# A change to a kernel

A Trainium2 kernel in raw Bass for eight cores. Each change is traced through the code before it is run; then its result is given, and at the end why.

## The inputs

From the reference program:

~~~python
kernel_name = 'mk_seq_preln_d1_jaxref_1024_e77b6c'
~~~

The reference program's inputs, by name, type and shape, before any split over the cores:

~~~text
L0_attn_x: float32 [8, 4096, 1024]
L0_attn_norm_weight: float32 [1024]
L0_attn_w_qkv: float32 [384, 1024]
L0_attn_temperature: float32 [8, 1, 1]
L0_attn_w_out: float32 [1024, 128]
L0_ffn_W_Q: float32 [1024, 1024]
L0_ffn_W_K: float32 [1024, 1024]
L0_ffn_W_O: float32 [1024, 1024]
L0_ffn_W_inv: float32 [1024, 1024]
L0_ffn_V_fwd: float32 [8, 1024, 64]
L0_ffn_W_fwd: float32 [8, 1024, 64]
L0_ffn_U_fwd: float32 [8, 1024, 64]
L0_ffn_b_fwd: float32 [8, 1024]
L0_ffn_V_inv: float32 [8, 1024, 64]
L0_ffn_W_inv_exp: float32 [8, 1024, 64]
L0_ffn_U_inv: float32 [8, 1024, 64]
L0_ffn_b_inv: float32 [8, 1024]
L0_ffn_router_w1: float32 [1024, 1024]
L0_ffn_router_b1: float32 [1024]
L0_ffn_router_w2: float32 [8, 1024]
L0_ffn_router_b2: float32 [8]
L0_ffn_alpha_bi: float32 []
L0_ffn_expert_bias: float32 [8]
~~~

## The kernel

This version passes the check below. Parts that the changes do not touch are left out, as marked.

~~~python
import numpy as np
import concourse.bass as bass
import concourse.mybir as mybir
from concourse.bass_utils import run_bass_kernel_spmd
F32 = mybir.dt.float32
BF16 = mybir.dt.bfloat16
AF = mybir.ActivationFunctionType
ALU = mybir.AluOpType
AX = mybir.AxisListType
D = 1024
T = 4096
NCH = 8
HEADS = 8
KEXP = 8
KR = 512
TILE = 512
NT = T // TILE
EPS_LN = 1e-5
EPS_RMS = 1e-6
def _pack_cm(m):
    r, c = m.shape
    return np.ascontiguousarray(
        m.reshape(r // 128, 128, c).transpose(1, 0, 2).reshape(128, -1))
def _pack_halves(m):
    p = _pack_cm(m).reshape(128, NCH, 2, 512)
    return np.ascontiguousarray(p.transpose(0, 2, 1, 3).reshape(128, -1))
def _tiles(xb):
    return np.ascontiguousarray(
        xb.reshape(NT, TILE, NCH, 128).transpose(0, 3, 2, 1).reshape(NT * 128, NCH * TILE))
def _host_prep(inp):
# ... lines 31 to 58 left out
    for name, key in (("r2b", "router_b2"), ("eb", "expert_bias")):
        col = np.zeros((128, 1), dtype=np.float32)
        col.reshape(4, 32)[:, 0:16] = np.tile(g["L0_ffn_" + key].reshape(8), 2)
# ... lines 62 to 66 left out
    al[:, 8:16] = alpha
    w["alpha16"] = al.reshape(128, 1)
    w["ident"] = np.eye(128, dtype=np.float32)
    mask = np.full((128, 128), -30000.0, dtype=np.float32)
    for h in range(HEADS):
        mask[16 * h:16 * h + 16, 16 * h:16 * h + 16] = 0.0
    w["mask"] = mask
    token = 128 * np.arange(4)[:, None, None] + 32 * np.arange(4)[None, None, :] + np.arange(32)[None, :, None]
    nv = 1.0 / (TILE * np.arange(NT)[None, None, :, None] + token[:, :, None, :] + 1.0)
    w["nvinv"] = np.repeat(nv.reshape(128, NT * 4, 1), 2, axis=2).reshape(128, -1).astype(np.float32)
    return xs, w
FOLD = {"UO": 0, "hF": 16, "M": 32, "vF": 48, "hI": 56, "vI": 72, "C": 80, "BF": 88, "BI": 96, "end": 104}
def _pieces():
    order = []
    for t in range(NT):
        order += [("x", t, 0), ("x", t, 1)]
    for q in (0, 2):
        order += [("U", q), ("U", q + 1), ("WOT", q), ("WOT", q + 1)]
    order += [("R1T", q) for q in range(2)]
    order += [("WQ", q) for q in range(4)]
    order += [("R1T", q) for q in range(2, 4)]
    return {p: i for i, p in enumerate(order)}
PIECE = _pieces()
def rch(ap_, c, w=TILE):
    return ap_[:, c * w:(c + 1) * w]
PROJ_AT = [(), (0,), (1, 2), (), (3,), (4, 5), (6, 7), ()]
def _vorder():
    order = []
    for s in range(NT):
        for k in range(NCH):
            if s + 1 < NT:
                order += [(s + 1, "proj", p) for p in PROJ_AT[k]]
        if s >= 1:
            order += [(s - 1, "out", k) for k in range(NCH)]
        for k in range(NCH):
            order += [(s, "yw", k), (s, "xv", k)]
    order += [(NT - 1, "out", k) for k in range(4)]
    return {g: i for i, g in enumerate(order)}
VSLOT = _vorder()
SQ_ALL = 3
END_BANKS = (0, 1, 2, 7)
def vslot(s, what, k):
    return VSLOT[(s, what, k)]
def build_program():
    nc = bass.Bass("TRN2", target_bir_lowering=False)
    dx = nc.dram_tensor("xT", [NT * 128, NCH * TILE], F32, kind="ExternalInput").ap()
    dout = nc.dram_tensor("outT", [NT * 128, NCH * TILE], F32, kind="ExternalOutput").ap()
    dwts = nc.dram_tensor("wts_by_expert", [NT, 32, TILE], BF16).ap()
    dw = {}
    for name, shape in [
        ("wqkvT", [128, NCH * 384]), ("woutT", [128, 1024]),
        ("WQ", [128, NCH * D]), ("WK", [128, NCH * D]), ("WIN", [128, NCH * D]),
        ("WINT", [128, NCH * D]), ("R1T", [128, NCH * D]), ("WOT", [128, NCH * D]),
        ("U", [128, NCH * D]), ("bT", [128, NCH * 32]), ("R2", [128, 2 * NCH * 32]),
        ("Vf", [128, NCH * KR]), ("Wf", [128, NCH * KR]),
        ("Vix", [128, NCH * KR]), ("Wiy", [128, NCH * KR]),
        ("gamma", [128, 8]), ("r1b", [128, 8]), ("temp", [128, 1]),
        ("r2b", [128, 1]), ("eb", [128, 1]), ("alpha", [128, 1]), ("alpha16", [128, 1]),
        ("ident", [128, 128]), ("mask", [128, 128]), ("nvinv", [128, NT * 8]),
    ]:
        dw[name] = nc.dram_tensor(name, shape, F32, kind="ExternalInput").ap()
    def sb(name, shape, dtype):
        return nc.alloc_sbuf_tensor(name, shape, dtype).ap()
    AhF = sb("AhF", [128, NCH * D], BF16)
    AhI = sb("AhI", [128, NCH * D], BF16)
    AvFI = sb("AvFI", [128, 2 * NCH * KR], BF16)
    AvF, AvI = AvFI[:, 0:NCH * KR], AvFI[:, NCH * KR:2 * NCH * KR]
    R1Tb = nc.alloc_sbuf_tensor("R1Tb", [128, NCH * D], BF16)
    Bfi = R1Tb.ap()
    R1Tb = R1Tb.ap()
    BF, BI = Bfi[:, 0:NCH * KR], Bfi[:, NCH * KR:2 * NCH * KR]
    UO = sb("UO", [128, NCH * D], BF16)
# ... lines 139 to 143 left out
    m2b = sb("m2b", [128, TILE], F32)
    varb = sb("varb", [128, TILE], F32)
    ssb0 = sb("ssb0", [128, TILE], F32)
# ... lines 147 to 149 left out
    nvinvS = sb("nvinvS", [128, NT * 8], F32)
    negid = sb("negid", [128, 128], BF16)
    invd = sb("invd", [128, 128], BF16)
# ... lines 153 to 156 left out
    epsB = sb("epsB", [128, 1], F32)
    maskS = sb("maskS", [128, 128], F32)
# ... lines 159 to 163 left out
    r2bS = sb("r2bS", [128, 1], F32)
    ebS = sb("ebS", [128, 1], F32)
    bias2 = sb("bias2", [128, 1], F32)
    alphaS = sb("alphaS", [128, 1], F32)
    alpha16 = sb("alpha16S", [128, 1], F32)
    nqk = sb("nqk", [128, 2 * NT], F32)
    sqn = sb("sqn", [128, 2], F32)
    rqk = sb("rqk", [128, 2], F32)
    sclq = sb("sclq", [128, 1], F32)
    smx1 = sb("smx1", [128, 1], F32)
    smx2 = sb("smx2", [128, 1], F32)
    carry = sb("carry", [128, NCH], F32)
    smxM = sb("smxM", [128, 8], F32)
    sumM = sb("sumM", [128, 8], F32)
    smxQ = sb("smxQ", [128, 8], F32)
    wts = sb("wts", [128, 128], BF16)
    wtsT = sb("wtsT", [128, 128], BF16)
    lgsb = sb("lgsb", [128, 128], F32)
    lgT = sb("lgT", [128, 128], F32)
    SBUF_TOP = 229344
    base = (nc._sbuf_addr_for_side("left") + 31) // 32 * 32
    KB = 1024
    def at(name, shape, dtype, off):
        size = int(np.prod(shape[1:])) * mybir.dt.size(dtype)
        assert base + off + size <= SBUF_TOP, (name, base + off + size - SBUF_TOP)
        return nc.alloc_sbuf_tensor_at(name, shape, dtype, offset=base + off).ap()
# ... lines 190 to 213 left out
    Ab = at("Ab", [128, 128], BF16, 53 * KB)
    ybuf = [at("ybuf0", [128, NCH * TILE], F32, 64 * KB),
            at("ybuf1", [128, NCH * TILE], F32, 0),
            at("ybuf2", [128, NCH * TILE], F32, 16 * KB)]
    cumS = at("cumS", [128, NCH * TILE], F32, 32 * KB)
    P2 = at("P2", [128, NCH * TILE], BF16, 48 * KB)
    yn = [at("yn0", [128, NCH * TILE], BF16, 88 * KB), at("yn1", [128, NCH * TILE], BF16, 56 * KB)]
    hsb = [at(f"hsb{i}", [128, TILE], BF16, (80 + i if i < 6 else 94 + i) * KB) for i in range(8)]
    accM = at("accM", [128, TILE], F32, 86 * KB)
    hiM = at("hiM", [128, TILE], BF16, 96 * KB)
    loM = at("loM", [128, TILE], BF16, 97 * KB)
    hiS = at("hiS", [128, TILE], BF16, 98 * KB)
    loS = at("loS", [128, TILE], BF16, 99 * KB)
    bank = [nc.alloc_psum_tensor(f"pb{i}", [128, 512], F32).ap() for i in range(8)]
    bank16 = [x.bitcast(BF16) for x in bank]
    names = (
        "ld_wqkv0", "ld_wqkv1", "ld_gamma", "ld_temp", "ld_mask", "ld_identf", "ld_r1b", "ld_r2b", "ld_eb",
        "ld_alpha", "ld_alpha16", "ld_nvinv", "ld_identb", "ld_wout", "ld_R2", "ld_bT",
        "ld_WINT", "ld_Vf", "ld_Vix", "ld_WIN", "ld_Wiy",
        "ld_WK", "ld_Wf", "st_in0", "st_in1", "st_in2", "st_in3", "st_in4", "st_in5", "st_cast", "y_in0", "y_in1", "y_in2", "out_st",
        "consts", "wq_gv", "wq_ga", "wq_mean", "wq_c", "a_msq", "a_sq", "a_sqv", "a_m2", "a_var", "a_ln", "a_s",
        "a_qkv", "a_ev", "a_tr", "a_trs", "a_gram", "a_nsq",
        "eth", "n_sum", "n_sqrt", "n_max", "n_rec", "n_scl", "t_rk", "rk_row", "t_col", "colsb",
        "s_scale", "s_mask", "s_max", "s_exp", "s_sum", "s_rec", "s_A", "t_wat", "wat",
        "t_bO", "bO", "bias2", "fold_mm", "fold_a", "fold_v", "proj0", "res0",
        "sq", "sumM", "sumS", "hiM", "hiS", "splitM", "splitS", "negm", "msq", "negm_sb", "m2",
        "var", "ln", "rstd", "cen", "norm", "h_mm", "gelu", "lg_mm", "lg_ev", "lt", "smax", "ssub", "sexp",
        "ssum", "srec", "snv", "wprod", "wts", "w_out", "wfm", "w_in", "wmul", "e_mm", "e_ev", "v_mm", "v_ev", "carry",
    )
    S = {n: nc.alloc_semaphore(n) for n in names}
    def tensor_program(e):
        def cast(*piece):
            e.wait_ge(S["st_cast"], PIECE[piece] + 1)
        def a_stats(t, h):
            b = t % 2
            if t >= 2 and h == 0:
# ... lines 250 to 260 left out
        def a_qkv(t, oc, h):
            g = 3 * t + oc
            cast("x", t, h)
            if g >= 4 and h == 0:
                e.wait_ge(S["a_ev"], g - 3)
            for c in range(4 * h, 4 * h + 4):
                if g == 0:
                    e.wait_ge(S["wq_c"], c + 1)
                i = e.matmul(bank[2 + g % 4], wqc[:, c * 384 + oc * 128:c * 384 + (oc + 1) * 128],
                             rch(x16[t % 3], c), start=(c == 0), stop=(c == NCH - 1))
            if h == 1:
                i.then_inc(S["a_qkv"], 1)
        def a_transpose(t):
            e.wait_ge(S["a_ev"], 3 * t + 2)
            if t >= 1:
                e.wait_ge(S["a_trs"], t)
            for k in range(4):
                e.transpose(bank16[6][:, k * 256:k * 256 + 128],
                            qk[t % 2][:, k * 128:(k + 1) * 128], identb)
                i = e.transpose(bank16[6][:, k * 256 + 128:k * 256 + 256],
                                qk[t % 2][:, TILE + k * 128:TILE + (k + 1) * 128], identb)
            i.then_inc(S["a_tr"], 1)
        def a_gram(t):
            e.wait_ge(S["a_trs"], t + 1)
            for k in range(4):
                i = e.matmul(bank[7][:, 0:128], trs[t % 2][:, k * 256:k * 256 + 128],
                             trs[t % 2][:, k * 256 + 128:k * 256 + 256],
                             start=(t == 0 and k == 0), stop=(t == NT - 1 and k == 3))
            i.then_inc(S["a_gram"], 1)
        e.wait_ge(S["consts"], 1)
        for c in range(NCH):
            e.wait_ge(S["wq_gv" if c < 6 else "wq_ga"], c % 6 + 1)
            i = e.matmul(bank[7][:, 0:384], invd, wqc[:, c * 384:(c + 1) * 384], start=(c == 0),
                         stop=(c == NCH - 1))
# ... lines 295 to 306 left out
        a_stats(1, 1)
        e.wait_ge(S["ld_identb"], 16)
        for t in range(1, NT):
            if t >= 2:
# ... lines 311 to 321 left out
        def fold_group(g, lhs, lw, lo, rhs, rw, ro):
            if g >= 4:
                e.wait_ge(S["fold_a" if g % 2 == 0 else "fold_v"], (g - 4) // 2 + 1)
            for c in range(NCH):
                i = e.matmul(bank[g % 4], lhs[:, c * lw + lo:c * lw + lo + 128],
                             rhs[:, c * rw + ro:c * rw + ro + 512] if rw < D else
                             rhs.rearrange("p (q c n) -> p q c n", q=4, c=NCH)[:, ro // 256:ro // 256 + 2, c, :],
                             start=(c == 0), stop=(c == NCH - 1))
            i.then_inc(S["fold_mm"], 1)
        def fold_wide(name, k0, k1, lhs, rhs):
            for k in range(k0, k1):
                if name == "M":
                    fold_group(FOLD[name] + k, lhs, D, (k % 8) * 128, rhs, D, (k // 8) * 512)
                elif name == "hF":
                    if k in (0, 2, 4, 6):
                        cast("WQ", k // 2)
                    fold_group(FOLD[name] + k, lhs, 256, (k % 8) // 2 * 2048 + (k % 2) * 128, rhs, 512,
                               (k // 8) * 4096)
                elif name == "UO":
                    fold_group(FOLD[name] + k, lhs, 512, (k % 8) // 4 * 4096 + (k % 4) * 128,
                               rhs, 512, (k // 8) * 4096)
                else:
                    fold_group(FOLD[name] + k, lhs, D, (k % 8) * 128, rhs, 512, (k // 8) * 4096)
        def fold_narrow(name, lhs, rhs):
            for k in range(NCH):
                if name == "vF":
                    fold_group(FOLD[name] + k, lhs, 256, k // 2 * 2048 + (k % 2) * 128, rhs, KR, 0)
                else:
                    fold_group(FOLD[name] + k, lhs, D, k * 128, rhs, KR, 0)
        def mean(s):
            e.wait_ge(S["splitM"], s + 1)
            if s >= 1:
                e.wait_ge(S["var"], s)
            e.matmul(bank[7], negid, hiM, start=True, stop=False)
            e.matmul(bank[7], negid, loM, start=False, stop=True).then_inc(S["negm"], 1)
        def squares(s):
            e.wait_ge(S["splitS"], s + 1)
            e.wait_ge(S["negm_sb"], s + 1)
            e.matmul(bank[7], invd, hiS, start=True, stop=False)
            e.matmul(bank[7], invd, loS, start=False, stop=True).then_inc(S["msq"], 1)
        e.wait_ge(S["a_var"], NT)
        cast("WOT", 1)
        fold_wide("UO", 0, 1, Ub, WOTb)
        a_gram(NT - 1)
        fold_wide("UO", 1, 4, Ub, WOTb)
        cast("U", 3)
        fold_wide("UO", 4, 6, Ub, WOTb)
        e.wait_ge(S["n_rec"], 1)
        e.wait_ge(S["ld_identf"], 16)
# ... lines 371 to 375 left out
        e.wait_ge(S["rk_row"], 1)
        e.matmul(bank[5][:, 0:128], ones1F, rkrow, start=True, stop=True).then_inc(S["t_col"], 1)
        fold_wide("UO", 10, 16, Ub, WOTb)
        e.wait_ge(S["ld_bT"], 16)
        e.wait_ge(S["colsb"], 1)
        for half in range(2):
# ... lines 382 to 389 left out
        e.wait_ge(S["s_A"], 1)
        e.wait_ge(S["ld_wout"], 16)
        for half in range(2):
            e.matmul(bank[6 + half], Ab, woutb[:, half * 512:(half + 1) * 512], start=True,
                     stop=True).then_inc(S["t_wat"], 1)
        fold_wide("hF", 2, 6, WQb, R1Tb)
        e.wait_ge(S["wat"], 2)
        e.wait_ge(S["bO"], 1)
        for oc in range(NCH):
            if oc >= 2:
                e.wait_ge(S["res0"], oc - 1)
            e.matmul(bank[4 + oc % 2], WATb[:, oc * 128:(oc + 1) * 128], vfm[:, 0:TILE], start=True,
                     stop=True).then_inc(S["proj0"], 1)
            if oc == 2:
                cast("R1T", 3)
            fold_wide("hF", 6 + oc, 7 + oc, WQb, R1Tb)
        fold_wide("hF", 14, 16, WQb, R1Tb)
        e.wait_ge(S["ld_WINT"], 16)
        fold_wide("M", 0, 16, WINTb, WQb)
        mean(0)
        e.wait_ge(S["ld_Vf"], 16)
        fold_narrow("vF", WQb, Vfb)
        squares(0)
        e.wait_ge(S["fold_a"], FOLD["vF"] // 2)
        e.wait_ge(S["fold_v"], FOLD["vF"] // 2)
        fold_wide("hI", 0, 16, Mb, R1Tb)
        e.wait_ge(S["ld_Vix"], 16)
        fold_narrow("vI", Mb, Vixb)
        e.wait_ge(S["ld_WIN"], 16)
        e.wait_ge(S["ld_Wiy"], 16)
        fold_narrow("C", WINb, Wiyb)
        e.wait_ge(S["ld_WK"], 16)
        e.wait_ge(S["ld_Wf"], 16)
        fold_narrow("BF", WKb, Wfb)
        e.wait_ge(S["fold_a"], FOLD["BF"] // 2)
        e.wait_ge(S["fold_v"], FOLD["BF"] // 2)
        fold_narrow("BI", WKb, Cb)
        def v_bank(g):
            if g >= 4:
                e.wait_ge(S["v_ev"], g - 3)
            return 3 + g % 4
        def h_group(s, br, jc):
            n = 16 * s + (8 if br else 0) + jc
            if n >= 2:
                e.wait_ge(S["gelu"], n - 1)
            w = AhI if br else AhF
            for c in range(NCH):
                i = e.matmul(bank[n % 2], w[:, c * D + jc * 128:c * D + (jc + 1) * 128],
                             rch(yn[s % 2], c), start=(c == 0), stop=(c == NCH - 1))
            i.then_inc(S["h_mm"], 1)
        def logits(s, b):
            e.wait_ge(S["gelu"], 16 * s + 4 * b + 4)
            if b == 0 and s >= 1:
                e.wait_ge(S["lg_ev"], s)
            for k in range(4 * b, 4 * b + 4):
                for j in range(4):
                    i = e.matmul(bank[2][32 * j:32 * j + 32, 0:128], rch(R2b, k, 32), rch(hsb[k % 8], j, 128),
                                 start=(k == 0), stop=(k == 15), tile_position=(0, 32 * j))
            i.then_inc(S["lg_mm"], 1)
        def proj(s, oc):
            k = v_bank(vslot(s, "proj", oc))
            e.matmul(bank[k], WATb[:, oc * 128:(oc + 1) * 128], vfm[:, s * TILE:(s + 1) * TILE],
                     start=True, stop=True).then_inc(S["v_mm"], 1)
        def branch_mm(s, what, kc):
            k = v_bank(vslot(s, what, kc))
            wide = (BF, BI) if what == "yw" else (AvF, AvI)
            w = wide[kc // 4]
            for c in range(NCH):
                i = e.matmul(bank[k], w[:, c * KR + (kc % 4) * 128:c * KR + (kc % 4 + 1) * 128],
                             rch(yn[s % 2], c), start=(c == 0), stop=(c == NCH - 1))
            i.then_inc(S["v_mm"], 1)
        def end_out(dst, dc, k0, k1, start, stop):
            for kc in range(k0, k1):
                if dc == 0:
                    e.wait_ge(S["wmul"], NCH * (NT - 1) + kc + 1)
                i = e.matmul(dst, UO[:, kc * D + dc * 128:kc * D + (dc + 1) * 128], rch(P2, kc),
                             start=(start and kc == k0), stop=(stop and kc == k1 - 1))
            return i
        def end_bias(dst, dc, start, stop):
            j = dc % 4
            return e.matmul(dst, bO[32 * j:32 * j + 32, (dc // 4) * 128:(dc // 4 + 1) * 128],
                            wfm[32 * j:32 * j + 32, :], start=start, stop=stop, tile_position=(32 * j, 0))
        def out_group(s, dc):
            k = v_bank(vslot(s, "out", dc))
            for kc in range(NCH):
                if dc == 0:
                    e.wait_ge(S["wmul"], NCH * s + kc + 1)
                e.matmul(bank[k], UO[:, kc * D + dc * 128:kc * D + (dc + 1) * 128], rch(P2, kc),
                         start=(kc == 0), stop=False)
        def out_bias(s, i):
            e.wait_ge(S["wfm"], 16 * (s + 1))
            for j in range(4):
                k = 3 + vslot(s, "out", 4 * i + j) % 4
                e.matmul(bank[k], bO[32 * j:32 * j + 32, i * 128:(i + 1) * 128], wfm[32 * j:32 * j + 32, :],
                         start=False, stop=True, tile_position=(32 * j, 0)).then_inc(S["v_mm"], 1)
        e.wait_ge(S["ld_R2"], 16)
        for s in range(NT):
            more, last = s + 1 < NT, s + 1 == NT
            e.wait_ge(S["norm"], NCH * (s + 1))
            for jc in range(NCH):
                if s == 0 and jc < 2:
                    e.wait_ge(S["fold_a" if jc == 0 else "fold_v"], FOLD["end"] // 2 - 1)
                h_group(s, 0, jc)
                if s == 0 and jc == 1:
                    e.wait_ge(S["fold_a"], FOLD["end"] // 2)
                    e.wait_ge(S["fold_v"], FOLD["end"] // 2)
                if more:
                    for k in PROJ_AT[jc]:
                        proj(s + 1, k)
            for half in range(2):
# ... lines 500 to 502 left out
                    out_bias(s - 1, half)
                    for b in ((0, 1), (2,))[half]:
                        logits(s, b)
                for jc in range(4 * half, 4 * half + 4):
                    h_group(s, 1, jc)
                    if s == 0 and jc % 4 == 0:
                        for b in ((0, 1), (2,))[half]:
                            logits(s, b)
                    if more and jc == 3:
                        mean(s + 1)
                    if more and jc == 5:
                        squares(s + 1)
            for kc in range(NCH):
                branch_mm(s, "yw", kc)
                if kc == 0:
                    logits(s, 3)
                branch_mm(s, "xv", kc)
        e.wait_ge(S["lg_ev"], NT)
        e.wait_ge(S["gelu"], 16 * NT)
        e.wait_ge(S["var"], NT)
        for dc in range(4):
            end_out(bank[v_bank(vslot(NT - 1, "out", dc))], dc, 0, 4, True, False)
# ... lines 525 to 527 left out
        for dc in range(4):
            end_bias(bank[3 + vslot(NT - 1, "out", dc) % 4], dc, False, True).then_inc(S["v_mm"], 1)
        for dc in range(4, 8):
            end_bias(bank[END_BANKS[dc % 4]], dc, True, False)
        for dc in range(4, 8):
            end_out(bank[END_BANKS[dc % 4]], dc, 0, 8, False, True).then_inc(S["e_mm"], 1)
    def vector_program(e):
        for ap_, val in ((negid, -1.0 / 1024.0), (invd, 1.0 / 1024.0), (ones1F, 1.0), (onesCol, 1.0),
# ... lines 536 to 538 left out
        def a_sq_tail(t):
            part = slice(5 * TILE, NCH * TILE)
            e.wait_ge(S["st_cast"], PIECE[("x", t, 1)] + 1)
            e.wait_ge(S["a_msq"], 2 * t)
            e.tensor_mul(xsq[:, part], x16[t % 3][:, part], x16[t % 3][:, part]).then_inc(S["a_sqv"], 1)
# ... lines 544 to 555 left out
        def a_var(t):
            e.wait_ge(S["a_msq"], 2 * t + 2)
            e.wait_ge(S["a_m2"], t + 1)
            if t >= 1:
                e.wait_ge(S["a_ln"], t)
            e.tensor_sub(varb[64:128, :], bank[t % 2][64:128, :], m2b[64:128, :]).then_inc(S["a_var"], 1)
        def a_qkv(t):
            e.wait_ge(S["a_s"], 2 * (t + 1))
            for oc in range(3):
                g = 3 * t + oc
                e.wait_ge(S["a_qkv"], g + 1)
                if oc < 2 and t >= 2:
                    e.wait_ge(S["a_tr"], t - 1)
                    e.wait_ge(S["a_nsq"], 2 * (t - 2) + oc + 1)
                dst = vfm[:, t * TILE:(t + 1) * TILE] if oc == 2 else rch(qk[t % 2], oc)
                e.tensor_mul(dst, bank[2 + g % 4], ssb[t % 2]).then_inc(S["a_ev"], 1)
        def a_trs(t):
            e.wait_ge(S["a_tr"], t + 1)
            if t >= 2:
                e.wait_ge(S["a_gram"], t - 1)
            e.tensor_copy(trs[t % 2], bank16[6]).then_inc(S["a_trs"], 1)
# ... lines 577 to 587 left out
        a_trs(NT - 1)
        def fold_ev(g):
            e.wait_ge(S["fold_mm"], g + 1)
            if g < FOLD["hF"] and g % 8 >= 4:
                e.wait_ge(S["ld_alpha"], 16)
                e.tensor_scalar_mul(fold_dst(g), bank[g % 4], alphaS).then_inc(S["fold_v"], 1)
            else:
                e.tensor_copy(fold_dst(g), bank[g % 4]).then_inc(S["fold_v"], 1)
        def add_squares(s, half):
            e.wait_ge(S["sq"], NCH * (s + 1))
            if s >= 1:
                e.wait_ge(S["ln"], s)
            part = slice(half * 256, (half + 1) * 256)
            e.reduce_sum(varb[:, part], yn[s % 2].rearrange("p (c t) -> p t c", c=NCH)[:, part, :],
                         AX.X).then_inc(S["sumS"], 1)
        def split_squares(s):
            e.wait_ge(S["sumS"], 2 * (s + 1))
            if s >= 1:
                e.wait_ge(S["msq"], s)
            e.tensor_copy(hiS, varb).then_inc(S["hiS"], 1)
            e.wait_ge(S["hiS"], s + 1)
            e.tensor_sub(loS, varb, hiS).then_inc(S["splitS"], 1)
        def variance(s):
            e.wait_ge(S["msq"], s + 1)
            e.wait_ge(S["m2"], s + 1)
            e.wait_ge(S["splitS"], s + 1)
            e.tensor_sub(varb, bank[7], m2b).then_inc(S["var"], 1)
        e.wait_ge(S["a_nsq"], 2 * NT)
        e.reduce_sum(sqn, nqk.rearrange("p (s t) -> p s t", s=2), AX.X).then_inc(S["n_sum"], 1)
        e.wait_ge(S["n_sqrt"], 1)
        e.tensor_scalar_max(rqk, rqk, 1e-12).then_inc(S["n_max"], 1)
        e.wait_ge(S["n_max"], 1)
        e.reciprocal(rqk, rqk).then_inc(S["n_rec"], 1)
        e.wait_ge(S["n_rec"], 1)
        e.wait_ge(S["eth"], 1)
        e.tensor_mul(sclq, rqk[:, 0:1], ethS).then_inc(S["n_scl"], 1)
# ... lines 624 to 631 left out
        e.wait_ge(S["ld_mask"], 16)
        e.tensor_add(simsb, simsb, maskS).then_inc(S["s_mask"], 1)
        e.wait_ge(S["s_mask"], 1)
        e.reduce_max(smx1, simsb, AX.X, negate=True).then_inc(S["s_max"], 1)
        fold_ev(11)
        e.wait_ge(S["s_exp"], 1)
        e.reduce_sum(smx2, simsb, AX.X).then_inc(S["s_sum"], 1)
        e.wait_ge(S["s_sum"], 1)
        e.reciprocal(smx2, smx2).then_inc(S["s_rec"], 1)
# ... lines 641 to 649 left out
        e.wait_ge(S["ld_eb"], 16)
        e.tensor_add(bias2, r2bS, ebS).then_inc(S["bias2"], 1)
        fold_ev(19)
        fold_ev(21)
        e.wait_ge(S["y_in0"], 16)
        for oc in range(NCH):
            e.wait_ge(S["proj0"], oc + 1)
            e.tensor_add(rch(ybuf[0], oc), rch(ybuf[0], oc), bank[4 + oc % 2]).then_inc(S["res0"], 1)
            if oc % 2 == 1:
                fold_ev(22 + oc)
        for g in range(31, 49, 2):
            fold_ev(g)
        add_squares(0, 0)
        fold_ev(49)
        fold_ev(51)
        add_squares(0, 1)
        split_squares(0)
        for g in range(53, 61, 2):
            fold_ev(g)
        variance(0)
        for g in range(61, FOLD["end"], 2):
            fold_ev(g)
        def residual(s, oc):
            g = vslot(s, "proj", oc)
            e.wait_ge(S["v_mm"], g + 1)
            y = rch(ybuf[s % 3], oc)
            e.tensor_add(y, y, bank[3 + g % 4]).then_inc(S["v_ev"], 1)
        def scan(s, kc):
            g = vslot(s, "yw", kc)
            n = NCH * s + kc
            e.wait_ge(S["v_mm"], g + 1)
            if s >= 1:
                e.wait_ge(S["carry"], n - 7)
                e.wait_ge(S["wmul"], n - 7)
            e.tensor_tensor_scan(rch(cumS, kc), onesCol.broadcast_to([128, TILE]), bank[3 + g % 4],
                                 carry[:, kc:kc + 1] if s > 0 else 0.0, ALU.mult,
                                 ALU.add).then_inc(S["v_ev"], 1)
            e.wait_ge(S["v_ev"], g + 1)
            e.tensor_copy(carry[:, kc:kc + 1],
                          rch(cumS, kc)[:, TILE - 1:TILE]).then_inc(S["carry"], 1)
        def product(s, kc):
            g = vslot(s, "xv", kc)
            e.wait_ge(S["v_mm"], g + 1)
            e.wait_ge(S["carry"], NCH * s + kc + 1)
            e.tensor_mul(rch(cumS, kc), rch(cumS, kc), bank[3 + g % 4]).then_inc(S["v_ev"], 1)
        def weighted(s, kc):
            e.wait_ge(S["w_in"], 32 * (s + 1))
            e.wait_ge(S["v_ev"], vslot(s, "xv", kc) + 1)
            e.tensor_mul(rch(P2, kc), rch(cumS, kc), rch(P2, kc)).then_inc(S["wmul"], 1)
        def logits_out(s):
            e.wait_ge(S["lg_mm"], 4 * (s + 1))
            e.tensor_scalar_add(lgsb, bank[2][:, 0:128], bias2).then_inc(S["lg_ev"], 1)
        def logits_by_token(s):
            e.wait_ge(S["lg_ev"], s + 1)
            e.transpose(lgT, lgsb).then_inc(S["lt"], 1)
        def by_expert(ap_):
            return ap_.rearrange("p (b z) -> p b z", z=32)[:, :, 0:16].rearrange("p b (r e) -> p b r e", r=2)
        def by_group(ap_):
            return ap_.rearrange("p (b r) -> p b r", r=2)
        def spread8(ap_):
            return by_group(ap_).unsqueeze(3).broadcast_to([128, 4, 2, 8])
        def softmax_front(s):
            e.wait_ge(S["lt"], s + 1)
            e.reduce_max(by_group(smxM), by_expert(lgT), AX.X, negate=True).then_inc(S["smax"], 1)
            e.wait_ge(S["smax"], s + 1)
            e.tensor_add(by_expert(wts), by_expert(lgT), spread8(smxM)).then_inc(S["ssub"], 1)
        def softmax_back(s):
            e.wait_ge(S["sexp"], s + 1)
            e.reduce_sum(by_group(sumM), by_expert(wts), AX.X).then_inc(S["ssum"], 1)
            e.wait_ge(S["ssum"], s + 1)
            e.reciprocal(sumM, sumM).then_inc(S["srec"], 1)
            e.wait_ge(S["srec"], s + 1)
            e.tensor_mul(smxQ, nvinvS[:, s * 8:(s + 1) * 8], sumM).then_inc(S["snv"], 1)
            e.wait_ge(S["snv"], s + 1)
            e.tensor_mul(by_expert(wts), by_expert(wts), spread8(smxQ)).then_inc(S["wprod"], 1)
# ... lines 725 to 728 left out
        def output(s, dc):
            g = vslot(s, "out", dc)
            e.wait_ge(S["v_mm"], g + 1)
            y = rch(ybuf[s % 3], dc)
            e.tensor_add(y, y, bank[3 + g % 4]).then_inc(S["v_ev"], 1)
        e.wait_ge(S["ld_nvinv"], 16)
        e.wait_ge(S["bias2"], 1)
        for s in range(NT):
# ... lines 737 to 744 left out
                    for p in PROJ_AT[k]:
                        residual(s + 1, p)
            if more:
                add_squares(s + 1, 0)
                add_squares(s + 1, 1)
            for dc in range(NCH):
                if s >= 1:
                    output(s - 1, dc)
                if more and dc == 3:
                    split_squares(s + 1)
            if more:
                variance(s + 1)
            for kc in range(NCH):
                scan(s, kc)
                if kc == 0:
                    logits_out(s)
                product(s, kc)
                if kc == 0:
                    logits_by_token(s)
                    softmax_front(s)
                if kc == 1:
                    softmax_back(s)
                if last and kc in (5, 7):
                    for k in range(2 * (kc - 5), 2 * (kc - 5) + 4):
# ... lines 769 to 775 left out
    def fold_dst(g):
        for name, dst, wide in (("BI", BI, False), ("BF", BF, False), ("C", Cb, False),
                                ("vI", AvI, False), ("hI", AhI, True), ("vF", AvF, False),
                                ("M", Mb, True), ("hF", AhF, True), ("UO", UO, True)):
            if g >= FOLD[name]:
                k = g - FOLD[name]
                return rch(dst, 2 * (k % 8) + k // 8 if wide else k)
    def scalar_program(e):
        def a_sq(t, h):
            part = slice(h * 2048, 4096 if h and t < SQ_ALL else 2048 + h * 512)
            if t == 0:
                e.wait_ge(S[f"st_in{h}"], 16)
                e.activation(xsq[:, part], stage[h], AF.Square).then_inc(S["a_sq"], 1)
                return
            e.wait_ge(S["st_cast"], PIECE[("x", t, h)] + 1)
            e.wait_ge(S["a_msq"], 2 * (t - 1) + h + 1)
            e.activation(xsq[:, part], x16[t % 3][:, part], AF.Square).then_inc(S["a_sq"], 1)
        def a_mean_square(t):
            e.wait_ge(S["a_msq"], 2 * t + 2)
            if t >= 1:
                e.wait_ge(S["a_s"], 2 * t)
            e.activation(m2b[64:128, :], bank[t % 2][0:64, :], AF.Square).then_inc(S["a_m2"], 1)
        def a_scale(t):
            e.wait_ge(S["a_var"], t + 1)
            e.activation(m2b[64:128, :], varb[64:128, :], AF.Ln, bias=epsA[64:128, :],
                         scale=1.0 + EPS_RMS).then_inc(S["a_ln"], 1)
            e.wait_ge(S["a_ln"], t + 1)
            if t >= 2:
                e.wait_ge(S["a_ev"], 3 * (t - 1))
            for rows in (slice(64, 128), slice(0, 64)):
                e.activation(ssb[t % 2][rows, :], m2b[64:128, :], AF.Exp, scale=-0.5).then_inc(S["a_s"], 1)
        def a_norm(t, side):
            e.wait_ge(S["a_ev"], 3 * t + side + 1)
            if t + side >= 1:
                e.wait_ge(S["a_nsq"], 2 * t + side)
            e.activation(nsqj, rch(qk[t % 2], side), AF.Square,
                         accum_out=nqk[:, side * NT + t:side * NT + t + 1]).then_inc(S["a_nsq"], 1)
        e.wait_ge(S["consts"], 1)
        e.wait_ge(S["ld_temp"], 16)
        e.activation(ethS, tempS, AF.Exp).then_inc(S["eth"], 1)
        e.wait_ge(S["ld_gamma"], 16)
        e.wait_ge(S["ld_wqkv1"], 16)
        for c in range(6, NCH):
            e.activation(rch(wqc, c, 384), rch(wqf, c, 384), AF.Copy,
                         scale=gammaS[:, c:c + 1]).then_inc(S["wq_ga"], 1)
        a_sq(0, 0)
        a_sq(0, 1)
# ... lines 823 to 838 left out
        a_norm(NT - 1, 1)
        def fold_ev(g):
            e.wait_ge(S["fold_mm"], g + 1)
            if g < FOLD["hF"] and g % 8 >= 4:
                e.wait_ge(S["ld_alpha"], 16)
                e.activation(fold_dst(g), bank[g % 4], AF.Copy, scale=alphaS).then_inc(S["fold_a"], 1)
            else:
                e.copy(fold_dst(g), bank[g % 4]).then_inc(S["fold_a"], 1)
# ... lines 847 to 858 left out
        e.wait_ge(S["s_max"], 1)
        e.activation(simsb, simsb, AF.Exp, bias=smx1).then_inc(S["s_exp"], 1)
        for g in (12, 14):
            fold_ev(g)
        e.wait_ge(S["ld_alpha16"], 16)
        e.wait_ge(S["t_bO"], 1)
        e.activation(bO, bank[4][:, 0:256], AF.Copy, scale=alpha16).then_inc(S["bO"], 1)
        for g in range(16, 30, 2):
            fold_ev(g)
        for c in range(NCH):
            fold_ev(30 + 2 * c)
            e.wait_ge(S["res0"], c + 1)
            e.activation(rch(yn[0], c), rch(ybuf[0], c), AF.Square).then_inc(S["sq"], 1)
        fold_ev(46)
        def mean_square(s):
            e.wait_ge(S["negm"], s + 1)
            e.activation(m2b, bank[7], AF.Square).then_inc(S["m2"], 1)
            e.activation(accM, bank[7], AF.Copy).then_inc(S["negm_sb"], 1)
        def scale(s):
            e.wait_ge(S["var"], s + 1)
            e.activation(m2b, varb, AF.Ln, bias=epsB).then_inc(S["ln"], 1)
            e.wait_ge(S["ln"], s + 1)
            if s >= 1:
                e.wait_ge(S["norm"], NCH * s)
            e.activation(ssb0, m2b, AF.Exp, scale=-0.5).then_inc(S["rstd"], 1)
        mean_square(0)
        for g in range(48, 62, 2):
            fold_ev(g)
        scale(0)
        e.activation(tabS, onesCol, AF.Gelu)
        for g in range(62, FOLD["end"], 2):
            fold_ev(g)
        def gelu(s, k):
            n = 16 * s + k
            e.wait_ge(S["h_mm"], n + 1)
            if n >= 8:
                e.wait_ge(S["lg_mm"], (n - 8) // 4 + 1)
            e.activation(hsb[n % 8], bank[n % 2], AF.Gelu,
                         bias=r1bS[:, k % 8:k % 8 + 1]).then_inc(S["gelu"], 1)
        def square(s, c):
            e.wait_ge(S["v_ev"], vslot(s, "proj", c) + 1)
            e.activation(rch(yn[s % 2], c), rch(ybuf[s % 3], c), AF.Square).then_inc(S["sq"], 1)
        e.wait_ge(S["ld_r1b"], 16)
        for s in range(NT):
            more = s + 1 < NT
            for jc in range(NCH):
                gelu(s, jc)
                if more and jc >= 1:
                    for k in PROJ_AT[jc - 1]:
                        square(s + 1, k)
            for jc in range(NCH):
                gelu(s, 8 + jc)
                if more and jc == 3:
                    mean_square(s + 1)
            if more:
                scale(s + 1)
            e.wait_ge(S["ssub"], s + 1)
            w16 = wts.rearrange("p (b z) -> p b z", z=32)[:, :, 0:16]
            e.activation(w16, w16, AF.Exp).then_inc(S["sexp"], 1)
            if more:
                e.activation(tabS, onesCol, AF.Gelu)
    def sync_program(e):
        def stage_in(src, *piece):
            n = PIECE[piece]
            if n >= 6:
                e.wait_ge(S["st_cast"], n - 5)
            if n in (6, 7):
                e.wait_ge(S["a_sq"], n - 5)
            e.dma_start(out=stage[n % 6], in_=src).then_inc(S[f"st_in{n % 6}"], 16)
        def x_load(t):
            for h in range(2):
                stage_in(dx[t * 128:(t + 1) * 128, h * 2048:(h + 1) * 2048], "x", t, h)
        def weight_load(name, q):
            stage_in(dw[name][:, q * 2048:(q + 1) * 2048], name, q)
        e.dma_start(out=gammaS, in_=dw["gamma"]).then_inc(S["ld_gamma"], 16)
        e.dma_start(out=tempS, in_=dw["temp"]).then_inc(S["ld_temp"], 16)
        for h in range(2):
            e.dma_start(out=wqf[:, h * 1536:(h + 1) * 1536],
                        in_=dw["wqkvT"][:, h * 1536:(h + 1) * 1536]).then_inc(S[f"ld_wqkv{h}"], 16)
        for t in range(3):
            x_load(t)
        for t in range(3, NT):
            x_load(t)
        for dst, name in ((identf, "ident"), (alphaS, "alpha"), (alpha16, "alpha16"), (r1bS, "r1b"),
                          (r2bS, "r2b"), (ebS, "eb"), (nvinvS, "nvinv"), (maskS, "mask")):
            key = {"ident": "ld_identf"}.get(name, "ld_" + name)
            e.dma_start(out=dst, in_=dw[name]).then_inc(S[key], 16)
        for q in (0, 2):
            for name in ("U", "WOT"):
                weight_load(name, q)
                weight_load(name, q + 1)
        for q in range(2):
            weight_load("R1T", q)
        for q in range(4):
# ... lines 953 to 955 left out
        def load(s):
            e.dma_start(out=ybuf[s % 3], in_=dx[s * 128:(s + 1) * 128, :]).then_inc(S[f"y_in{s % 3}"], 16)
        e.wait_ge(S["a_qkv"], 3 * NT)
        e.wait_ge(S["a_msq"], 2 * NT)
        load(0)
        e.wait_ge(S["fold_mm"], FOLD["BF"])
        load(1)
        e.wait_ge(S["fold_mm"], FOLD["BI"])
        load(2)
        def spread(s):
            e.wait_ge(S["wts"], s + 1)
            e.dma_start(out=dwts[s].rearrange("e (j c) -> j e c", j=4), in_=wtsT).then_inc(S["w_out"], 16)
            e.wait_ge(S["w_out"], 16 * (s + 1))
            if s >= 1:
                e.wait_ge(S["v_mm"], vslot(s - 1, "out", NCH - 1) + 1)
            for h in range(2):
                src = dwts[s][0:16, :].rearrange("(k h) t -> h k t", h=2)[h]
                e.dma_start(out=P2[64 * h:64 * h + 64, :].rearrange("p (k t) -> p k t", k=NCH),
                            in_=src.unsqueeze(0).broadcast_to([64, NCH, TILE])).then_inc(S["w_in"], 16)
            e.dma_start(out=wfm, in_=dwts[s].unsqueeze(0).broadcast_to([4, 32, TILE])).then_inc(S["wfm"], 16)
        for s in range(NT - 1):
            spread(s)
# ... lines 978 to 986 left out
        for dc in range(NCH):
# ... lines 988 to 991 left out
            e.dma_start(out=dout[s * 128:(s + 1) * 128, dc * TILE:(dc + 1) * TILE],
                        in_=rch(ybuf[s % 3], dc)).then_inc(S["out_st"], 16)
        e.wait_ge(S["out_st"], 64 * (NT - 1) + 16 * NCH)
    def gpsimd_program(e):
        def load(dst, name, key):
            e.dma_start(out=dst, in_=dw[name]).then_inc(S[key], 16)
        def stage_out(dst, *piece):
            n = PIECE[piece]
            e.wait_ge(S[f"st_in{n % 6}"], 16 * (n // 6 + 1))
            e.tensor_copy(dst, stage[n % 6]).then_inc(S["st_cast"], 1)
        def x_cast(t):
            if t >= 3:
                e.wait_ge(S["a_qkv"], 3 * (t - 2))
                e.wait_ge(S["a_sq"], 2 * (t - 2))
            for h in range(2):
                stage_out(x16[t % 3][:, h * 2048:(h + 1) * 2048], "x", t, h)
        def weight_cast(dst, name, q):
            stage_out(dst[:, q * 2048:(q + 1) * 2048], name, q)
# ... lines 1010 to 1028 left out
        def sum_chunks(s):
            y = ybuf[s % 3]
            for c in range(1, NCH):
                if s == 0:
                    e.wait_ge(S["res0"], c + 1)
                else:
                    e.wait_ge(S["v_ev"], vslot(s, "proj", c) + 1)
                if c == 1:
                    if s >= 1:
                        e.wait_ge(S["cen"], NCH * s)
                    e.tensor_add(accM, rch(y, 0), rch(y, 1)).then_inc(S["sumM"], 1)
                else:
                    e.wait_ge(S["sumM"], 7 * s + c - 1)
                    e.tensor_add(accM, accM, rch(y, c)).then_inc(S["sumM"], 1)
            e.wait_ge(S["sumM"], 7 * (s + 1))
            if s >= 1:
                e.wait_ge(S["negm"], s)
            e.tensor_copy(hiM, accM).then_inc(S["hiM"], 1)
            e.wait_ge(S["hiM"], s + 1)
            e.tensor_sub(loM, accM, hiM).then_inc(S["splitM"], 1)
        def normalise(s):
            y, out = ybuf[s % 3], yn[s % 2]
            e.wait_ge(S["negm"], s + 1)
            e.wait_ge(S["negm_sb"], s + 1)
            e.wait_ge(S["splitS"], s + 1)
            for c in range(NCH):
                e.tensor_add(rch(out, c), rch(y, c), accM).then_inc(S["cen"], 1)
            e.wait_ge(S["rstd"], s + 1)
            for c in range(NCH):
                e.wait_ge(S["cen"], NCH * s + c + 1)
                e.tensor_mul(rch(out, c), rch(out, c), ssb0).then_inc(S["norm"], 1)
        e.wait_ge(S["t_bO"], 1)
        load(WINTb, "WINT", "ld_WINT")
        load(Vfb, "Vf", "ld_Vf")
        load(Vixb, "Vix", "ld_Vix")
        sum_chunks(0)
        e.wait_ge(S["fold_mm"], FOLD["vF"])
        load(WINb, "WIN", "ld_WIN")
        e.wait_ge(S["fold_mm"], FOLD["hI"])
        load(Wiyb, "Wiy", "ld_Wiy")
        load(WKb, "WK", "ld_WK")
        normalise(0)
        e.wait_ge(S["fold_mm"], FOLD["C"])
        load(Wfb, "Wf", "ld_Wf")
        for s in range(1, NT):
# ... lines 1074 to 1095 left out
    return np.ascontiguousarray(np.stack(outs, axis=0))
~~~

## The check

Each version is built for the chip and then run in the instruction-level simulator with its race detector on. The run must end, and the outputs must be finite and agree with the reference within bounds. A version can fail by a data race, a semaphore race, a deadlock, NaN or inf, wrong values, a read of memory that it has not written, or a refusal by the build. The simulator fills memory that was never written with NaN and refuses most reads of bytes that still belong to an earlier tile.

## Change 1, to the kernel above

~~~diff
--- before.py
+++ after.py
@@ -73,6 +73,7 @@
     w["mask"] = mask
     token = 128 * np.arange(4)[:, None, None] + 32 * np.arange(4)[None, None, :] + np.arange(32)[None, :, None]
     nv = 1.0 / (TILE * np.arange(NT)[None, None, :, None] + token[:, :, None, :] + 1.0)
+    w["quad"] = np.tile(np.eye(32, dtype=np.float32) / D, (4, 4))
     w["nvinv"] = np.repeat(nv.reshape(128, NT * 4, 1), 2, axis=2).reshape(128, -1).astype(np.float32)
     return xs, w
 FOLD = {"UO": 0, "hF": 16, "M": 32, "vF": 48, "hI": 56, "vI": 72, "C": 80, "BF": 88, "BI": 96, "end": 104}
@@ -123,6 +124,7 @@
         ("gamma", [128, 8]), ("r1b", [128, 8]), ("temp", [128, 1]),
         ("r2b", [128, 1]), ("eb", [128, 1]), ("alpha", [128, 1]), ("alpha16", [128, 1]),
         ("ident", [128, 128]), ("mask", [128, 128]), ("nvinv", [128, NT * 8]),
+        ("quad", [128, 128]),
     ]:
         dw[name] = nc.dram_tensor(name, shape, F32, kind="ExternalInput").ap()
     def sb(name, shape, dtype):
@@ -173,6 +175,12 @@
     smx1 = sb("smx1", [128, 1], F32)
     smx2 = sb("smx2", [128, 1], F32)
     carry = sb("carry", [128, NCH], F32)
+    quadS = sb("quadS", [128, 128], F32)
+    red = sb("red", [128, 32], F32)
+    tokS = sb("tokS", [128, 32], F32)
+    m2t = sb("m2t", [128, 16], F32)
+    vart = sb("vart", [128, 16], F32)
+    rst = sb("rst", [128, 16], F32)
     smxM = sb("smxM", [128, 8], F32)
     sumM = sb("sumM", [128, 8], F32)
     smxQ = sb("smxQ", [128, 8], F32)
@@ -220,15 +228,11 @@
     yn = [at("yn0", [128, NCH * TILE], BF16, 88 * KB), at("yn1", [128, NCH * TILE], BF16, 56 * KB)]
     hsb = [at(f"hsb{i}", [128, TILE], BF16, (80 + i if i < 6 else 94 + i) * KB) for i in range(8)]
     accM = at("accM", [128, TILE], F32, 86 * KB)
-    hiM = at("hiM", [128, TILE], BF16, 96 * KB)
-    loM = at("loM", [128, TILE], BF16, 97 * KB)
-    hiS = at("hiS", [128, TILE], BF16, 98 * KB)
-    loS = at("loS", [128, TILE], BF16, 99 * KB)
     bank = [nc.alloc_psum_tensor(f"pb{i}", [128, 512], F32).ap() for i in range(8)]
     bank16 = [x.bitcast(BF16) for x in bank]
     names = (
         "ld_wqkv0", "ld_wqkv1", "ld_gamma", "ld_temp", "ld_mask", "ld_identf", "ld_r1b", "ld_r2b", "ld_eb",
-        "ld_alpha", "ld_alpha16", "ld_nvinv", "ld_identb", "ld_wout", "ld_R2", "ld_bT",
+        "ld_alpha", "ld_alpha16", "ld_nvinv", "ld_quad", "ld_identb", "ld_wout", "ld_R2", "ld_bT",
         "ld_WINT", "ld_Vf", "ld_Vix", "ld_WIN", "ld_Wiy",
         "ld_WK", "ld_Wf", "st_in0", "st_in1", "st_in2", "st_in3", "st_in4", "st_in5", "st_cast", "y_in0", "y_in1", "y_in2", "out_st",
         "consts", "wq_gv", "wq_ga", "wq_mean", "wq_c", "a_msq", "a_sq", "a_sqv", "a_m2", "a_var", "a_ln", "a_s",
@@ -236,8 +240,8 @@
         "eth", "n_sum", "n_sqrt", "n_max", "n_rec", "n_scl", "t_rk", "rk_row", "t_col", "colsb",
         "s_scale", "s_mask", "s_max", "s_exp", "s_sum", "s_rec", "s_A", "t_wat", "wat",
         "t_bO", "bO", "bias2", "fold_mm", "fold_a", "fold_v", "proj0", "res0",
-        "sq", "sumM", "sumS", "hiM", "hiS", "splitM", "splitS", "negm", "msq", "negm_sb", "m2",
-        "var", "ln", "rstd", "cen", "norm", "h_mm", "gelu", "lg_mm", "lg_ev", "lt", "smax", "ssub", "sexp",
+        "sq", "sumM", "sumS", "turn", "red", "tok", "tok_sb", "mrow", "m2",
+        "var", "ln", "rst", "rstd", "cen", "norm", "h_mm", "gelu", "lg_mm", "lg_ev", "lt", "smax", "ssub", "sexp",
         "ssum", "srec", "snv", "wprod", "wts", "w_out", "wfm", "w_in", "wmul", "e_mm", "e_ev", "v_mm", "v_ev", "carry",
     )
     S = {n: nc.alloc_semaphore(n) for n in names}
@@ -348,17 +352,11 @@
                     fold_group(FOLD[name] + k, lhs, 256, k // 2 * 2048 + (k % 2) * 128, rhs, KR, 0)
                 else:
                     fold_group(FOLD[name] + k, lhs, D, k * 128, rhs, KR, 0)
-        def mean(s):
-            e.wait_ge(S["splitM"], s + 1)
+        def token_sums(s):
+            e.wait_ge(S["red"], 2 * (s + 1))
             if s >= 1:
-                e.wait_ge(S["var"], s)
-            e.matmul(bank[7], negid, hiM, start=True, stop=False)
-            e.matmul(bank[7], negid, loM, start=False, stop=True).then_inc(S["negm"], 1)
-        def squares(s):
-            e.wait_ge(S["splitS"], s + 1)
-            e.wait_ge(S["negm_sb"], s + 1)
-            e.matmul(bank[7], invd, hiS, start=True, stop=False)
-            e.matmul(bank[7], invd, loS, start=False, stop=True).then_inc(S["msq"], 1)
+                e.wait_ge(S["tok_sb"], s)
+            e.matmul(bank[7][:, 0:32], quadS, red, start=True, stop=True).then_inc(S["tok"], 1)
         e.wait_ge(S["a_var"], NT)
         cast("WOT", 1)
         fold_wide("UO", 0, 1, Ub, WOTb)
@@ -406,10 +404,10 @@
         fold_wide("hF", 14, 16, WQb, R1Tb)
         e.wait_ge(S["ld_WINT"], 16)
         fold_wide("M", 0, 16, WINTb, WQb)
-        mean(0)
         e.wait_ge(S["ld_Vf"], 16)
         fold_narrow("vF", WQb, Vfb)
-        squares(0)
+        e.wait_ge(S["ld_quad"], 16)
+        token_sums(0)
         e.wait_ge(S["fold_a"], FOLD["vF"] // 2)
         e.wait_ge(S["fold_v"], FOLD["vF"] // 2)
         fold_wide("hI", 0, 16, Mb, R1Tb)
@@ -509,9 +507,7 @@
                         for b in ((0, 1), (2,))[half]:
                             logits(s, b)
                     if more and jc == 3:
-                        mean(s + 1)
-                    if more and jc == 5:
-                        squares(s + 1)
+                        token_sums(s + 1)
             for kc in range(NCH):
                 branch_mm(s, "yw", kc)
                 if kc == 0:
@@ -595,23 +591,42 @@
                 e.tensor_copy(fold_dst(g), bank[g % 4]).then_inc(S["fold_v"], 1)
         def add_squares(s, half):
             e.wait_ge(S["sq"], NCH * (s + 1))
-            if s >= 1:
-                e.wait_ge(S["ln"], s)
             part = slice(half * 256, (half + 1) * 256)
             e.reduce_sum(varb[:, part], yn[s % 2].rearrange("p (c t) -> p t c", c=NCH)[:, part, :],
                          AX.X).then_inc(S["sumS"], 1)
-        def split_squares(s):
-            e.wait_ge(S["sumS"], 2 * (s + 1))
+        def turn_sums(s):
             if s >= 1:
-                e.wait_ge(S["msq"], s)
-            e.tensor_copy(hiS, varb).then_inc(S["hiS"], 1)
-            e.wait_ge(S["hiS"], s + 1)
-            e.tensor_sub(loS, varb, hiS).then_inc(S["splitS"], 1)
+                e.wait_ge(S["tok"], s)
+            for k, src in ((1, varb), (0, accM)):
+                if k:
+                    e.wait_ge(S["sumS"], 2 * (s + 1))
+                else:
+                    e.wait_ge(S["sumM"], 7 * (s + 1))
+                    e.wait_ge(S["red"], 2 * s + 1)
+                e.transpose(m2b, src).then_inc(S["turn"], 1)
+                e.wait_ge(S["turn"], 2 * s + 2 - k)
+                e.reduce_sum(red[:, 16 * k:16 * k + 16], m2b.rearrange("p (b c) -> p b c", c=32),
+                             AX.X).then_inc(S["red"], 1)
+        def over_partitions(ap_):
+            return ap_.unsqueeze(2).broadcast_to([128, 16, 32])
+        def mean_row(s):
+            e.wait_ge(S["tok"], s + 1)
+            e.tensor_copy(tokS, bank[7][:, 0:32]).then_inc(S["tok_sb"], 1)
+            e.wait_ge(S["tok_sb"], s + 1)
+            e.wait_ge(S["turn"], 2 * (s + 1))
+            e.transpose(accM.rearrange("p (b c) -> p b c", c=32),
+                        over_partitions(tokS[:, 0:16])).then_inc(S["mrow"], 1)
         def variance(s):
-            e.wait_ge(S["msq"], s + 1)
+            e.tensor_mul(m2t, tokS[:, 0:16], tokS[:, 0:16]).then_inc(S["m2"], 1)
             e.wait_ge(S["m2"], s + 1)
-            e.wait_ge(S["splitS"], s + 1)
-            e.tensor_sub(varb, bank[7], m2b).then_inc(S["var"], 1)
+            if s >= 1:
+                e.wait_ge(S["ln"], s)
+            e.tensor_sub(vart, tokS[:, 16:32], m2t).then_inc(S["var"], 1)
+        def rstd_row(s):
+            e.wait_ge(S["rst"], s + 1)
+            if s >= 1:
+                e.wait_ge(S["norm"], NCH * s)
+            e.transpose(ssb0.rearrange("p (b c) -> p b c", c=32), over_partitions(rst)).then_inc(S["rstd"], 1)
         e.wait_ge(S["a_nsq"], 2 * NT)
         e.reduce_sum(sqn, nqk.rearrange("p (s t) -> p s t", s=2), AX.X).then_inc(S["n_sum"], 1)
         e.wait_ge(S["n_sqrt"], 1)
@@ -663,11 +678,16 @@
         fold_ev(49)
         fold_ev(51)
         add_squares(0, 1)
-        split_squares(0)
-        for g in range(53, 61, 2):
-            fold_ev(g)
+        fold_ev(53)
+        turn_sums(0)
+        fold_ev(55)
+        mean_row(0)
+        fold_ev(57)
         variance(0)
-        for g in range(61, FOLD["end"], 2):
+        fold_ev(59)
+        fold_ev(61)
+        rstd_row(0)
+        for g in range(63, FOLD["end"], 2):
             fold_ev(g)
         def residual(s, oc):
             g = vslot(s, "proj", oc)
@@ -751,11 +771,13 @@
                 if s >= 1:
                     output(s - 1, dc)
                 if more and dc == 3:
-                    split_squares(s + 1)
-            if more:
-                variance(s + 1)
+                    turn_sums(s + 1)
+                    mean_row(s + 1)
+                    variance(s + 1)
             for kc in range(NCH):
                 scan(s, kc)
+                if more and kc == 0:
+                    rstd_row(s + 1)
                 if kc == 0:
                     logits_out(s)
                 product(s, kc)
@@ -870,18 +892,13 @@
             e.wait_ge(S["res0"], c + 1)
             e.activation(rch(yn[0], c), rch(ybuf[0], c), AF.Square).then_inc(S["sq"], 1)
         fold_ev(46)
-        def mean_square(s):
-            e.wait_ge(S["negm"], s + 1)
-            e.activation(m2b, bank[7], AF.Square).then_inc(S["m2"], 1)
-            e.activation(accM, bank[7], AF.Copy).then_inc(S["negm_sb"], 1)
         def scale(s):
             e.wait_ge(S["var"], s + 1)
-            e.activation(m2b, varb, AF.Ln, bias=epsB).then_inc(S["ln"], 1)
+            if s >= 1:
+                e.wait_ge(S["rstd"], s)
+            e.activation(rst, vart, AF.Ln, bias=epsB).then_inc(S["ln"], 1)
             e.wait_ge(S["ln"], s + 1)
-            if s >= 1:
-                e.wait_ge(S["norm"], NCH * s)
-            e.activation(ssb0, m2b, AF.Exp, scale=-0.5).then_inc(S["rstd"], 1)
-        mean_square(0)
+            e.activation(rst, rst, AF.Exp, scale=-0.5).then_inc(S["rst"], 1)
         for g in range(48, 62, 2):
             fold_ev(g)
         scale(0)
@@ -908,8 +925,6 @@
                         square(s + 1, k)
             for jc in range(NCH):
                 gelu(s, 8 + jc)
-                if more and jc == 3:
-                    mean_square(s + 1)
             if more:
                 scale(s + 1)
             e.wait_ge(S["ssub"], s + 1)
@@ -940,7 +955,7 @@
         for t in range(3, NT):
             x_load(t)
         for dst, name in ((identf, "ident"), (alphaS, "alpha"), (alpha16, "alpha16"), (r1bS, "r1b"),
-                          (r2bS, "r2b"), (ebS, "eb"), (nvinvS, "nvinv"), (maskS, "mask")):
+                          (r2bS, "r2b"), (ebS, "eb"), (nvinvS, "nvinv"), (maskS, "mask"), (quadS, "quad")):
             key = {"ident": "ld_identf"}.get(name, "ld_" + name)
             e.dma_start(out=dst, in_=dw[name]).then_inc(S[key], 16)
         for q in (0, 2):
@@ -1040,19 +1055,12 @@
                 else:
                     e.wait_ge(S["sumM"], 7 * s + c - 1)
                     e.tensor_add(accM, accM, rch(y, c)).then_inc(S["sumM"], 1)
-            e.wait_ge(S["sumM"], 7 * (s + 1))
-            if s >= 1:
-                e.wait_ge(S["negm"], s)
-            e.tensor_copy(hiM, accM).then_inc(S["hiM"], 1)
-            e.wait_ge(S["hiM"], s + 1)
-            e.tensor_sub(loM, accM, hiM).then_inc(S["splitM"], 1)
         def normalise(s):
             y, out = ybuf[s % 3], yn[s % 2]
-            e.wait_ge(S["negm"], s + 1)
-            e.wait_ge(S["negm_sb"], s + 1)
-            e.wait_ge(S["splitS"], s + 1)
+            e.wait_ge(S["mrow"], s + 1)
+            e.wait_ge(S["sumS"], 2 * (s + 1))
             for c in range(NCH):
-                e.tensor_add(rch(out, c), rch(y, c), accM).then_inc(S["cen"], 1)
+                e.tensor_sub(rch(out, c), rch(y, c), accM).then_inc(S["cen"], 1)
             e.wait_ge(S["rstd"], s + 1)
             for c in range(NCH):
                 e.wait_ge(S["cen"], NCH * s + c + 1)
~~~

### Trace

1. The hunks, in order.
- Host: adds `w["quad"]`, `np.tile(eye(32)/D, (4, 4))`, giving [128,128].
- DRAM: adds the `quad` input.
- SBUF: adds `quadS`, `red`, `tokS`, `m2t`, `vart` and `rst`. It drops the overlay names `hiM`, `loM`, `hiS`, `loS`.
- Semaphores: adds `ld_quad`, `turn`, `red`, `tok`, `tok_sb`, `mrow`, `rst`. It removes `hiM`, `hiS`, `splitM`, `splitS`, `negm`, `msq`, `negm_sb`. Seven in, seven out.
- PE: `mean` and `squares` become one `token_sums` into `bank[7][:, 0:32]`, called after vF and at `jc == 3`.
- DVE: `turn_sums`, `mean_row`, `variance` and `rstd_row` replace `split_squares` and the old `variance`; the prologue and loop calls move.
- ACT: `mean_square` is gone; `scale` works on `vart` and `rst`.
- SP: loads `quadS`.
- Pool: the split is dropped; `normalise` subtracts `accM` and waits on `mrow` and `sumS`.

2. Does the arithmetic give per-token sums? The Trainium skill's VectorE page says a DVE transpose acts on independent 32×32 blocks. So `m2b[32q+i, 32b+j] = src[32q+j, 32b+i]`, and the reduce over `c` gives `red[32q+i, b]`, the sum over quadrant q's partitions for token 32b+i. The matmul computes lhsT.T @ rhs with `quadS[k,p] = 1/1024` where k and p agree mod 32, so it adds the four quadrants. `tokS[p, b]` is the mean of token 32b + p%32 on every quadrant, and columns 16 to 31 hold the mean square, since k=1 is `varb`. The arithmetic holds.

3. Does the way back hold? `over_partitions(tokS[:, 0:16])` has element [32q+i, b, c] = tokS[32q+i, b]. Its block transpose puts tok[32b+i] at [32q+c, 32b+i], which is the mean of column 32b+i on every partition. `rstd_row` does the same for `rst`. The sign is consistent: the row is now +mean and Pool uses `tensor_sub`. The variance is `tokS[:, 16:32] - m2t`, or E[x²] − mean², then Ln with `epsB` and Exp at −0.5.

4. Are the operands legal? `quadS` and `red` are both F32 in SBUF, and the output is 32 F32 columns of one bank. DVE reads bank 7 and writes SBUF; Pool touches only SBUF. Each transpose has equal in and out shapes, both dimensions multiples of 32 and F32 on both sides. The zero-step 3-D source is new; a source that repeats is a plain read pattern, but the Trainium skill does not say how the DVE transpose takes a 3-D pattern. This remains a residual risk, not a finding.

5. Who writes the new bytes first? `quadS`: SP DMA with `then_inc(S["ld_quad"], 16)`, keyed `"ld_" + name`; PE waits `ld_quad >= 16`. `red[:, 16:32]` and `red[:, 0:16]`: two reduces, and PE waits `red >= 2*(s+1)`. `tokS`: `tok_sb`. `m2t`: `m2`. `vart`: ACT waits `var >= s+1`. `rst`: Ln, waits `ln`, Exp, then DVE waits `rst >= s+1`. Each has a writer before its reader. How `_host_prep`'s dictionary reaches the run is not printed, but `quad` has the same name on both sides.

6. Can `m2b` and `red` be overwritten early? Trip s=0: transpose `varb`, turn=1, wait 1; reduce, red=1; wait sumM 7 and red 1; transpose `accM`, turn=2, wait 2; reduce, red=2. Trip s=1 begins with `tok >= 1`, whose matmul waited `red >= 2`, so both reduces and the matmul read are past. At s=7 the values are tok 7, turn 15 then 16, red 15. In the A phase ACT wrote and read `m2b`; DVE waited `a_s >= 2*(t+1)` in `a_qkv`, so that use is finished.

7. Is `accM` safe among DVE and Pool? Pool's seventh add gives sumM 7(s+1); DVE waits it, transposes, and `mean_row` waits `turn >= 2(s+1)` before writing the row. Pool's `normalise` waits `mrow`, and the next `sum_chunks` starts only at `cen >= NCH*s`. One owner at a time; no unordered pair.

8. `add_squares` lost `ln >= s`. Does `varb` lose its protection? ACT no longer reads `varb` in this phase. Its reader is the DVE transpose, and DVE itself waited `turn >= 2s+1` before going on. This closes. `normalise` lost `splitS`, which stood for the finished read of the squares in `yn`; `sumS >= 2*(s+1)` stands for it now.

9. The small buffers across tiles. `vart` rewrite waits `ln >= s`, so Ln has read it. `rst` rewrite waits `rstd >= s`, so the transpose has read it. `ssb0` rewrite waits `norm >= 8s`, so Pool's multiplies are past. `tokS` rewrite in `mean_row(s+1)` follows sumM 7(s+2), which followed `cen >= 8(s+1)`, which followed `mrow >= s+1`; the two variance reads precede `var`, ACT's `rst` and DVE's own `rstd_row(s)` wait. `m2t` follows that same chain.

10. Bank 7. `token_sums(0)` comes after PE waited `wat >= 2`, so the earlier use is evacuated. Later trips wait `tok_sb >= s`. At the end PE waits `var >= NT` = 8, and `var` 8 follows `tok_sb` 8, so `END_BANKS` may take bank 7. No collision. The matmul has `start=True`, so no stale accumulation.

11. Does the prologue block? PE group 55 needs fold_v (51)//2+1 = 26, which is DVE's eviction of 51, before `turn_sums(0)`. PE then waits red 2; DVE reaches it after fold_ev(53), needing sumM 7 from Pool, which needs only `res0`. tok=1 frees PE for 56 onward. Group 59 needs fold_v 28, g=55, evicted before `mean_row(0)`. DVE evicts 57, then gives var 1. ACT after 60 waits var 1, then gives rst 1. DVE evicts 59 and 61 (group 61 needs 57 only), then `rstd_row(0)` waits rst 1. Group 65 needs 61, already evicted. The odd groups 53, 55, 57, 59, 61, 63… are all still covered. No cycle.

12. Does the steady loop block? `jc == 3` lies in half 0, so PE waits red 2(s+2) after issuing `out_bias(s-1, 0)`. DVE has outputs 0 to 3 available, then `turn_sums(s+1)`; nothing there needs PE beyond those. tok lets DVE finish `mean_row` and `variance` (ln s+1 is from the previous trip), then outputs 4 to 7. ACT finishes its sixteen gelus and runs `scale(s+1)` on var s+2. DVE's `rstd_row(s+1)` comes after `scan(s, 0)`; that scan needs yw 0, issued by PE after every h group, so ACT's gelu inputs exist. `norm >= 8(s+1)` was already met at PE's trip start. Trip s=7 has `more` false and skips all of it. The Pool loop body and DVE's loop head are left out and cannot be examined.

13. Space: 960 bytes are added per partition to the fixed area, raising `base`. Some fixed and overlay buffers are left out, so the total cannot be formed.

14. Weighing: arithmetic, counts, overlays and bank use all close. The riskiest new access is DVE's rewrite of `accM` in `mean_row`, closed by `e.wait_ge(S["turn"], 2 * (s + 1))` before and `mrow` after. The residual risks are the zero-step 3-D transpose and the unseen space margin. The forecast is that it will pass.

Verdict before the run: it passes the check (chance of passing: 77 in 100).

### Result

The version passed the check. It also gave the right result on a Trainium2 chip.

## Why change 1 passed

A near version failed with a data race:

~~~text
PsumBankConflict: PSUM bank conflict (core 0): DVE READ(pb7) and the earlier Activation READ(pb7) both use PSUM bank 7, partitions 0-31, and nothing orders them: the earlier instruction is Activation instruction #110 and engine DVE is only synchronized with Activation instructions through #107.
Prior Instruction I-7350 : ACT Activation out=[dt.float32@m2t_set:[[16, 128], [1, 16]]] in=[dt.float32@pb7_set:[[512, 128], [1, 16]], 0, 1, 0] func=ActivationFunctionType.Square  update:S[m2]++1
Current Instruction I-5724 : DVE StreamTranspose out=[dt.float32@accM_86_set:[[512, 128], [1, 512]]] in=[dt.float32@pb7_set:[[512, 128], [1, 16], [0, 32]]]  update:S[mrow]++1
~~~

From that version to this one (the hunks that bear on the fault; 3 others are left out):

~~~diff
--- before.py
+++ after.py
@@ -611,12 +612,15 @@
         def mean_row(s):
             e.wait_ge(S["tok"], s + 1)
+            e.tensor_copy(tokS, bank[7][:, 0:32]).then_inc(S["tok_sb"], 1)
+            e.wait_ge(S["tok_sb"], s + 1)
             e.wait_ge(S["turn"], 2 * (s + 1))
             e.transpose(accM.rearrange("p (b c) -> p b c", c=32),
-                        over_partitions(bank[7][:, 0:16])).then_inc(S["mrow"], 1)
+                        over_partitions(tokS[:, 0:16])).then_inc(S["mrow"], 1)
         def variance(s):
+            e.tensor_mul(m2t, tokS[:, 0:16], tokS[:, 0:16]).then_inc(S["m2"], 1)
             e.wait_ge(S["m2"], s + 1)
             if s >= 1:
                 e.wait_ge(S["ln"], s)
-            e.tensor_sub(vart, bank[7][:, 16:32], m2t).then_inc(S["var"], 1)
+            e.tensor_sub(vart, tokS[:, 16:32], m2t).then_inc(S["var"], 1)
         def rstd_row(s):
             e.wait_ge(S["rst"], s + 1)
@@ -889,9 +893,4 @@
             e.activation(rch(yn[0], c), rch(ybuf[0], c), AF.Square).then_inc(S["sq"], 1)
         fold_ev(46)
-        def mean_square(s):
-            e.wait_ge(S["tok"], s + 1)
-            if s >= 1:
-                e.wait_ge(S["var"], s)
-            e.activation(m2t, bank[7][:, 0:16], AF.Square).then_inc(S["m2"], 1)
         def scale(s):
             e.wait_ge(S["var"], s + 1)
@@ -901,8 +900,5 @@
             e.wait_ge(S["ln"], s + 1)
             e.activation(rst, rst, AF.Exp, scale=-0.5).then_inc(S["rst"], 1)
-        for g in range(48, 56, 2):
-            fold_ev(g)
-        mean_square(0)
-        for g in range(56, 62, 2):
+        for g in range(48, 62, 2):
             fold_ev(g)
         scale(0)
@@ -930,6 +926,4 @@
             for jc in range(NCH):
                 gelu(s, 8 + jc)
-                if more and jc == 3:
-                    mean_square(s + 1)
             if more:
                 scale(s + 1)
~~~

Bank 7 could most easily have broken, because its token sums feed both the mean row and the variance. The PE fills it after `e.wait_ge(S["red"], 2 * (s + 1))`. One instruction on one engine then empties it: `e.tensor_copy(tokS, bank[7][:, 0:32]).then_inc(S["tok_sb"], 1)`, after `tok >= s + 1`. All later reads go to `tokS` in SBUF, and the next matmul, in `token_sums(s + 1)`, waits `tok_sb >= s + 1`.

In the near version ACT ran `e.activation(m2t, bank[7][:, 0:16], AF.Square)` and DVE transposed `bank[7][:, 0:16]`, both after `tok`. DVE waited on `m2` only later, in `variance`. The message names this pair: Activation I-7350 (instruction #110) and DVE I-5724 on pb7, partitions 0-31, with DVE synchronized with Activation only through #107.

The deciding rule is in the message and in the Trainium skill's PSUM page, which agree: two engines on one bank and quadrant must be ordered, even if both only read. The squaring now sits on DVE as `e.tensor_mul(m2t, tokS[:, 0:16], tokS[:, 0:16])`, and `mean_square` is gone. The version passed the simulator and, separately, gave the right result on a chip.

The trace in hindsight. The forecast was right. No step's conclusion is false, but step 11 words two things wrongly. PE never waits for `tok`: `red` 2 lets it go on to group 56, and `tok` 1 is its own count, which releases DVE. Pool also passes `t_bO >= 1` before `sum_chunks(0)`, so its sums need more than `res0`. Step 10 came nearest to the deciding point: `tok_sb >= s` keeps PE and DVE apart on bank 7. It did not say that ACT no longer reads the bank, which is the point the near version shows. Recounted: 960 bytes in step 13, and fold_v 26 and 28 in step 11, hold. The pass settles the doubts of steps 4 and 13 for this kernel: the transpose of a repeated 3-D source works, and the space suffices. Step 10's `wat >= 2` evacuation and step 12's Pool and DVE loop rested partly on left-out lines.

To carry over. When a change lets two engines consume one PSUM result, check that their accesses to that bank and quadrant are ordered even if both only read. A single evacuation to SBUF, with the next matmul waiting for it, removes the pair.
